# Transformer decoder block: causal self-attention, cross-attention and feed-forward with layer norms

A Trainium2 kernel in raw Bass, and a series of changes to it. Each change is traced through the code, then its result is given.

Each engine runs its own program in one block, ordered only by counting semaphores. Layer norms pass from Vector and Pool through PE transposes into PSUM banks 0 and 1 (`tp_full`), and Act copies them out (`tp_read`). Query and key projections are split into three bfloat16 parts by Act, Vector and Pool (`split_a`, `split_v`, `split_p`) and stored to DRAM. Attention then walks eight groups of four heads: PE makes scores, Act writes `exp` into three rotating `probs` slots, and Act copies and stores each group's heads (`heads_stored`). The feed-forward part works on high and low halves in `xn_r`, `hid_r` and `wf2r`, which reuse the bytes of `stacks` and `arena_p`.

## The inputs

The reference program's inputs, by name, type and shape:

~~~text
x: float32 [2, 1024, 256]
ctx_1024: float32 [2, 77, 256]
L0_xattn_Wq_s: float32 [16, 256, 16]
L0_xattn_bq_s: float32 [16, 16]
L0_xattn_Wk_s: float32 [16, 256, 16]
L0_xattn_bk_s: float32 [16, 16]
L0_xattn_Wv_s: float32 [16, 256, 16]
L0_xattn_bv_s: float32 [16, 16]
L0_xattn_W1: float32 [256, 256]
L0_xattn_b1: float32 [256]
L0_xattn_g1: float32 [256]
L0_xattn_be1: float32 [256]
L0_xattn_Wq_c: float32 [16, 256, 16]
L0_xattn_bq_c: float32 [16, 16]
L0_xattn_Wk_c: float32 [16, 256, 16]
L0_xattn_bk_c: float32 [16, 16]
L0_xattn_Wv_c: float32 [16, 256, 16]
L0_xattn_bv_c: float32 [16, 16]
L0_xattn_W2: float32 [256, 256]
L0_xattn_b2: float32 [256]
L0_xattn_g2: float32 [256]
L0_xattn_be2: float32 [256]
L0_xattn_g3: float32 [256]
L0_xattn_be3: float32 [256]
L0_xattn_Wf1: float32 [256, 1024]
L0_xattn_bf1: float32 [1024]
L0_xattn_Wf2: float32 [1024, 256]
L0_xattn_bf2: float32 [256]
~~~

## The kernel

This version passes the check below. Parts that the changes do not touch are left out, as marked.

~~~python
from contextlib import ExitStack
import concourse.bass as bass
from concourse import mybir
ALU = mybir.AluOpType
ACT = mybir.ActivationFunctionType
AX = mybir.AxisListType
F32 = mybir.dt.float32
F32R = mybir.dt.float32r
BF16 = mybir.dt.bfloat16
P = 128
B, T, C, H, D = 2, 1024, 256, 16, 16
S_CTX = 77
FF = 4 * C
EPS = 1e-5
HI, LO = 0, 1
PASSES = [(HI, HI), (HI, LO), (LO, HI)]
KC = C // P
CHUNK = 512
CT = CHUNK // P
NCH = B * T // CHUNK
TILES = T // P
GH = 4
NG = B * H // GH
GW = GH * D
PARTS = 3
QP = [0, 0, 0, 1, 1, 2]
KP = [0, 1, 2, 0, 1, 0]
ROWS = D * len(QP)
ROWS_S = ROWS + PARTS
SCALE = float(D) ** 0.5
NEG = -1e30
BANK = 512
M_BANKS = 3
S_BANKS = 3
P_SLOTS = 3
BQ_S, BK_S, BQ_C, BK_C, G1, BE1, G2, BE2, G3, BE3, BF1 = 0, 2, 4, 6, 8, 10, 12, 14, 16, 18, 20
NCOLS = 20 + FF // P
BV_S, B1, BV_C, B2, BF2 = range(5)
W1, WQ_C, W2 = 0, C, 2 * C
class Attention:
    def __init__(self, causal, keys, buffers, lead, gap, rows):
        self.causal, self.keys, self.nb = causal, keys, buffers
        self.kt = -(-keys // P)
        self.kp = min(P, keys)
        self.steps = []
        for tiles in ([[0], [1], [2], [3], [4, 5], [6, 7]] if causal else [[0]]):
            off, pieces = 0, []
            for i in tiles:
                w = T - i * P if causal else T
                pieces.append((i, T - w, w, off))
                off += w
            self.steps.append((pieces, off))
        self.n_steps = len(self.steps)
        self.units = [(ui, h, k) for ui, (_, width) in enumerate(self.steps)
                      for h in range(GH) for k in range(-(-width // BANK))]
        self.chunks = []
        for t in range(TILES):
            keys_t = (t + 1) * P if causal else keys
            for s in range(0, keys_t, BANK):
                w = min(BANK, keys_t - s)
                nh = min(BANK // w, GH)
                self.chunks += [(t, h, nh, s, w) for h in range(0, GH, nh)]
        if causal:
            ends = [max(u for u, (ui, _, _) in enumerate(self.units) if ui == step) for step in (2, 3, 5)]
            self.moves = dict(zip(("loaded", "inverted", "divided"), ((1, u) for u in ends)))
        else:
            self.moves = {"loaded": (2, 4), "inverted": (2, 7), "divided": (3, 6)}
        self.order(lead, gap, rows)
    def order(self, lead, gap, rows):
        def spread(costs):
            total, at, out = sum(costs), 0.0, []
            for c in costs:
                out.append(at / total)
                at += c
            return out
# ... lines 76 to 106 left out
    def unit_index(self, g, ui):
        return g * len(self.units) + sum(u[0] < ui for u in self.units)
    def behind(self, what, g, u):
        lag, unit = self.moves[what]
        return g - lag if g >= lag and u == unit else None
    def left(self, what):
        return range(NG - self.moves[what][0], NG)
    def step_end(self, g, u):
        ui = self.units[u][0]
        return ui if u + 1 == len(self.units) or self.units[u + 1][0] != ui else None
    def masks(self, g, ui):
        return self.kt * g + sum(len(pieces) for pieces, _ in self.steps[:ui + 1])
    def probs_slot(self, g, ui):
        return (self.n_steps * g + ui + (not self.causal)) % P_SLOTS
SELF = Attention(True, T, buffers=3, lead=1.35, gap=0.12, rows=[(6.8, 6.9, 7.15), (7.3, 7.4, 7.6)])
CROSS = Attention(False, S_CTX, buffers=5, lead=2.3, gap=0.5, rows=[(6.9, 7.0, 7.45), (7.5, 7.6, 7.99)])
SELF_EARLY = [14, 18, 22, 26, 30, 36, 44]
CROSS_EARLY = [12, 16]
def at_least(eng, sem, value):
    if not isinstance(value, int) or value > 0:
        eng.wait_ge(sem, value)
def build(nc, x, w_qkv, w_ctx, w_mid, w_f1, w_f2, ctx_t, cols, rows, out):
    x_d = x.rearrange("b t c -> (b t) c").rearrange("(n p) c -> p n c", p=P)
    out_d = out.rearrange("b t c -> (b t) c").rearrange("(n p) c -> p n c", p=P)
    q_dram = nc.dram_tensor("q_parts", (PARTS, NG, GW, T), BF16).ap()
    k_dram = nc.dram_tensor("k_parts", (PARTS, NG, GW, T), BF16).ap()
    qc_dram = nc.dram_tensor("qc_parts", (PARTS, NG, GW, T), BF16).ap()
    heads_dram = nc.dram_tensor("heads", (2, NG, GH, 2 * D, T), F32).ap()
    recip_dram = nc.dram_tensor("recip_rows", (2, NG // 2, 2 * GH, T), F32).ap()
    kc_dram = nc.dram_tensor("kc_parts", (PARTS, NG, GW, S_CTX), BF16).ap()
    with ExitStack() as ctx:
        def sb(name, shape, dt=F32):
            return ctx.enter_context(nc.sbuf_tensor(name, shape, dt))
        def sem(name):
            return ctx.enter_context(nc.semaphore(name))
# ... lines 142 to 157 left out
        with ExitStack() as self_only:
            arena_v = self_only.enter_context(nc.sbuf_tensor("arena_v", [P, NG * TILES * GW], F32))
# ... lines 160 to 181 left out
        with ExitStack() as attention_only:
            stacks = attention_only.enter_context(nc.sbuf_tensor("stacks", [ROWS_S, 6, GH, T], BF16))
            arena_p = attention_only.enter_context(nc.sbuf_tensor("arena_p", [P, P_SLOTS * GH * T], F32))
        q_stack = stacks[:, 0:5, :, :]
        k_self = stacks[:, 3:6, :, :]
        k_ctx = stacks[:, 5, :, :].rearrange("p h t -> p (h t)")[:, 0:NG * GH * S_CTX]\
            .rearrange("p (g h t) -> p g h t", g=NG, h=GH)
        probs = arena_p[:, :].rearrange("p (s h t) -> p s h t", s=P_SLOTS, h=GH)
        wf2r = sb("wf2r", [P, 2, FF // P, C], F32R)
        hid_r = sb("hid_r", [P, 2, FF // P, CHUNK], F32R)
        xn_r = sb("xn_r", [P, 2, 2, KC, CHUNK], F32R)
        at = [4 * 1024]
        def scratch(*shape):
            n = 1
            for s in shape:
                n *= s
            a = arena_p[:, at[0]:at[0] + n]
            at[0] += n
            names = "abcd"[:len(shape)]
            if len(shape) == 1:
                return a
            return a.rearrange("p (" + " ".join(names) + ") -> p " + " ".join(names),
                               **{k: s for k, s in zip(names, shape)})
# ... lines 205 to 207 left out
        ps = ctx.enter_context(nc.psum_tensor("ps", [P, 8, 512], F32))
# ... lines 209 to 219 left out
        tp_full, tp_read = sem("tp_full"), sem("tp_read")
        ring_full = sem("ring_full")
        acc_full, acc_read = sem("acc_full"), sem("acc_read")
        split_a, split_v, split_p = sem("split_a"), sem("split_v"), sem("split_p")
        parts_out = [sem(f"parts_out{s}") for s in range(4)]
        wf1_halves, wf2_halves = sem("wf1_halves"), sem("wf2_halves")
        xn_full, xn_low = sem("xn_full"), sem("xn_low")
        hid_full, hid_done, hid_low = sem("hid_full"), sem("hid_done"), sem("hid_low")
        out_done = sem("out_done")
        class Sems:
            def __init__(self, pre, a):
                s = lambda name: sem(f"{pre}_{name}")
                self.q_in = [s(f"q_in{p}") for p in range(a.nb)]
# ... lines 233 to 254 left out
        U_KC, U_QC, U_H = 4 * NCH, 4 * NCH + 2, 4 * NCH + 2 + 2 * NCH
        def split_unit(u):
            if u < U_KC:
                n, s = divmod(u, 4)
                dst, c0 = (q_dram, BQ_S) if s < 2 else (k_dram, BK_S)
                hh = s % 2
            elif u < U_QC:
                hh = u - U_KC
                d = [kc_dram[:, 4 * b + 2 * hh:4 * b + 2 * hh + 2, :, :] for b in range(B)]
                return B * S_CTX, BK_C + hh, [(a.rearrange("p g r t -> (g r) p t"), b * S_CTX, S_CTX)
                                              for b, a in enumerate(d)]
            else:
                n, hh = divmod(u - U_QC, 2)
                dst, c0 = qc_dram, BQ_C
            b, t0 = n // 2, (n % 2) * CHUNK
            a = dst[:, 4 * b + 2 * hh:4 * b + 2 * hh + 2, :, t0:t0 + CHUNK]
            return CHUNK, c0 + hh, [(a.rearrange("p g r t -> (g r) p t"), 0, CHUNK)]
        def parts_landed(u):
            return 16 * sum(2 if U_KC <= v < U_QC else 1 for v in range(u % 4, u + 1, 4))
        def unit_bank(u):
            if u < U_KC:
                return (2, 6, 7, 2)[u % 4]
            return (2, 6)[u % 2] if u < U_H else 2 + u % 4
        block = ctx.enter_context(nc.Block())
        @block.sync
        def _(sp):
# ... lines 281 to 307 left out
            def attention(a, s, lo, hi=None):
                def load_shift(g):
                    sp.wait_ge(s.max_read, a.use_at["shift", g] + 1)
                    for k in range(PARTS):
                        n = GH * TILES
                        dst = q_stack[ROWS + k:ROWS + k + 1, g % a.nb, :, :]
                        sp.dma_start(dst.rearrange("o h (i t) -> o (h i) t", t=P), shift_t[k * n:(k + 1) * n, :])\
                            .then_inc(s.shift_in[g % a.nb], 16)
                def load_heads(g):
                    if g % 2 == 0:
                        return
                    sp.wait_ge(s.heads_stored, 16 * (g + 1))
                    at_least(sp, s.heads_done, g // 2)
                    src = heads_dram[0 if a.causal else 1, g - 1:g + 1].rearrange("g h r t -> (g h) r t")
                    sp.dma_start(sums[:, :], src[:, D, :].rearrange("h (s c) -> h s c", c=sums.shape[1]))\
                        .then_inc(s.heads_in, 16)
                    sp.dma_start(heads_out[:, g // 2, :], src[:, 0:D, :]).then_inc(s.heads_in, 16)
                def spread_recips(g):
                    if g % 2 == 0:
                        return
                    sp.wait_ge(s.recips_done, g // 2 + 1)
                    dst = recip_dram[0 if a.causal else 1, g // 2]
                    sp.dma_start(dst.rearrange("h (s c) -> (h s) c", c=sums.shape[1]), sums[:, :])\
                        .then_inc(s.recips_stored, 16)
                    sp.wait_ge(s.recips_stored, 16 * (g // 2 + 1))
                    at_least(sp, s.heads_done, g // 2)
                    sp.dma_start(recips[:, :], dst.rearrange("h (o t) -> h o t", o=1).to_broadcast([2 * GH, D, T]))\
                        .then_inc(s.recips_in, 16)
                for op, *what in a.pe[lo:hi]:
                    if op == "m" and a.uses[what[0]][0] == "shift":
                        load_shift(a.uses[what[0]][1])
                    if op == "score" and a.behind("loaded", *what) is not None:
                        load_heads(a.behind("loaded", *what))
                    if op == "score" and a.behind("inverted", *what) is not None:
                        spread_recips(a.behind("inverted", *what))
                    if a.causal and op == "score" and what[0] == NG - 1 and a.step_end(*what) == 1:
                        sp.wait_ge(S1.v_set, NG)
                        sp.dma_start(wf1, w_f1.rearrange("(k p) n -> p k n", p=P)).then_inc(ff_in, 16)
                        sp.dma_start(wf2, w_f2.rearrange("(k p) n -> p k n", p=P)).then_inc(ff_in, 16)
                    if op == "score" and what[1] + 1 == len(a.units):
                        if what[0] + a.nb < NG:
                            load_stacks(a, s, what[0] + a.nb)
                        if a.causal and what[0] == NG - 3:
                            sp.wait_ge(S1.scores, len(a.units) * (NG - 2))
                            load_blocks(kc_dram, k_ctx.rearrange("p g h t -> p (g h) t"), KP, slice(0, NG), S2.k_in)
                if hi is None:
                    for g in range(NG):
                        if g in a.left("loaded"):
                            load_heads(g)
                        if g in a.left("inverted"):
                            spread_recips(g)
            def wait_parts(units):
                for slot in range(4):
                    sp.wait_ge(parts_out[slot], parts_landed(max(u for u in range(units) if u % 4 == slot)))
            for u in range(U_QC):
                if u == 2 * NCH:
                    wait_parts(2 * NCH)
# ... lines 365 to 391 left out
        def _(pool):
            c = [0]
            def made(ins, n=1):
                ins.then_inc(consts, 1)
                c[0] += 1
            made(pool.memset(identf[:, :], 0.0))
            made(pool.memset(identb[:, :], 0.0))
            made(pool.memset(maskb[:, :], 0.0))
            made(pool.memset(neghalf[:, :], -0.5))
            pool.wait_ge(consts, 4)
            for m in (identf, identb):
                made(pool.affine_select(out=m[:, :], in_=m[:, :], compare_op=ALU.not_equal, fill=1.0, base=0,
                                        pattern=[[-1, P]], channel_multiplier=1))
            made(pool.affine_select(out=maskb[:, :], in_=maskb[:, :], compare_op=ALU.is_ge, fill=NEG, base=0,
                                    pattern=[[-1, P]], channel_multiplier=1))
            def ln_root(k):
                pool.wait_ge(ln_var, k + 1)
                pool.tensor_scalar(veps[:, k % 2, :], mean_var[:, k % 2, :, 1], EPS, None, ALU.add)\
                    .then_inc(ln_veps, 1)
                pool.wait_ge(ln_veps, k + 1)
                pool.tensor_tensor(rstd[:, k % 2, :], veps[:, k % 2, :], neghalf[:, :], ALU.pow)\
                    .then_inc(ln_rstd, 1)
            def add_bias(k):
                n = k % NCH
                r = (B1, B2, BF2)[k // NCH]
                pool.wait_ge(ln_done, CT * (k + 1))
                if k == 0:
                    pool.wait_ge(row_in, 16)
                for j in range(CT):
                    xt = xs[:, n * CT + j, :]
                    ins = pool.tensor_tensor(xt, xt, row[:, r, :], ALU.add)
                ins.then_inc(bias_added, 1)
            def third_parts(*units):
                for u in units:
                    width, _, _ = split_unit(u)
                    p = parts[:, u % 4, :, 0:width]
                    pool.wait_ge(split_v, 2 * u + 2)
                    pool.tensor_tensor(p[:, 2, :], rest[:, u % 2, 0:width], p[:, 1, :], ALU.subtract)\
                        .then_inc(split_p, 1)
            def weight_halves(high, low, w, done):
                pool.tensor_copy(high, w).then_inc(done, 1)
                pool.wait_ge(done, 1)
                pool.tensor_tensor(low, w, high, ALU.subtract).then_inc(done, 1)
            def attention(a, s, lo=0, hi=None):
                def set_v(g):
                    pool.wait_ge(acc_read, 2 * a_at["v", 1 + 2 * (g // (NG // B))] + 2 if a.causal
                                 else 2 * a_at["vc", 0] + 2)
                    if a.causal:
                        at_least(pool, s.pv, a.n_steps * (g - 2))
                        src = v_self[:, g, :, :].rearrange("p i (h d) -> p i h d", d=D)
                        dst = v_group[:, g % 3, :, :, 0:D]
                    else:
                        src = v_ctx[:, :, :].rearrange("p g (h d) -> p g h d", d=D)
                        dst = v_group[0:S_CTX, 0, :, :, 0:D]
                    pool.tensor_copy(dst, src).then_inc(s.v_set, 1)
                def split_shift(g):
                    pool.wait_ge(s.maxima, g + 1)
                    m = max_a[:, g % 2, :, :].rearrange("p h i -> p (h i)")
                    base = 5 * g
                    pool.tensor_scalar(neg_m[:, :], m, -1.0, None, ALU.mult).then_inc(s.shift_step, 1)
                    pool.wait_ge(s.shift_step, base + 1)
                    pool.tensor_copy(shift[:, 0, :], neg_m[:, :]).then_inc(s.shift_step, 1)
                    pool.wait_ge(s.shift_step, base + 2)
                    pool.tensor_tensor(neg_r[:, :], neg_m[:, :], shift[:, 0, :], ALU.subtract)\
                        .then_inc(s.shift_step, 1)
                    pool.wait_ge(s.shift_step, base + 3)
                    pool.tensor_copy(shift[:, 1, :], neg_r[:, :]).then_inc(s.shift_step, 1)
                    pool.wait_ge(s.shift_step, base + 4)
                    pool.tensor_tensor(shift[:, 2, :], neg_r[:, :], shift[:, 1, :], ALU.subtract)\
                        .then_inc(s.shift_step, 1)
                def mask(g, ui):
                    pool.wait_ge(s.exps, a.unit_index(g, ui + 1))
                    for i, q0, w, off in a.steps[ui][0]:
                        blk = probs[:, a.probs_slot(g, ui), :, off:off + P]
                        pool.affine_select(out=blk, in_=blk, compare_op=ALU.is_ge, fill=0.0, base=0,
                                           pattern=[[0, GH], [1, P]], channel_multiplier=-1).then_inc(s.masked, 1)
                if lo == 0:
                    set_v(0)
                for op, *what in a.pe[lo:hi]:
                    if op == "m" and a.uses[what[0]] == ("chunk", a.uses[what[0]][1], len(a.chunks) - 1):
                        g = a.uses[what[0]][1]
                        split_shift(g)
                        if not a.causal and g in (NG - 5, NG - 4):
                            add_bias(NCH + 2 + g - (NG - 5))
                        if not a.causal and g == NG - 1:
                            pool.wait_ge(ff_in, 32)
                            weight_halves(*wf1r, wf1, wf1_halves)
                    if op == "norm":
                        ln_root((NCH if a.causal else 2 * NCH) + what[0])
                    if op == "score" and a.causal and a.step_end(*what) is not None:
                        mask(what[0], a.step_end(*what))
                        if a.step_end(*what) == 0 and what[0] + 1 < NG:
                            set_v(what[0] + 1)
            made(pool.memset(v_group[:, :, :, :, D:32], 1.0))
            for k in range(3):
                ln_root(k)
            add_bias(0)
            add_bias(1)
            third_parts(*range(0, 4))
            ln_root(3)
            third_parts(*range(4, 8))
            add_bias(2)
            third_parts(*range(8, 12))
            add_bias(3)
            pool.wait_ge(bias_added, NCH)
            made(pool.memset(k_self[ROWS:ROWS_S, :, :, :], 1.0))
            pool.wait_ge(consts, 9)
            third_parts(*range(12, U_QC))
            attention(SELF, S1)
            add_bias(NCH)
            add_bias(NCH + 1)
            third_parts(*range(U_QC, U_QC + 4))
# ... lines 504 to 508 left out
            attention(CROSS, S2, CROSS_EARLY[1])
            pool.wait_ge(S2.pv, CROSS.n_steps * NG)
            weight_halves(wf2r[:, HI], wf2r[:, LO], wf2, wf2_halves)
            add_bias(2 * NCH)
# ... lines 513 to 517 left out
        def _(act):
            def copy_norm(k):
                i, p = k, k % 2
                gcol, bcol = ((G1, BE1), (G2, BE2), (G3, BE3))[k // NCH]
                for kc in range(KC):
                    act.wait_ge(tp_full, 2 * i + kc + 1)
                    if kc == 0 and 2 <= k < NCH:
                        act.wait_ge(acc_full, 2 * a_at["v", k - 2] + 2)
                    if kc == 0 and NCH + 2 <= k < 2 * NCH:
                        act.wait_ge(ring_full, U_QC + 2 * (k - NCH - 2) + 2)
                    if kc == 0 and 2 * NCH + 2 <= k:
                        act.wait_ge(ring_full, U_H + 8 * (k - 2 * NCH - 2) + 8)
                        act.wait_ge(xn_low, KC * (k - 2 * NCH - 1))
                    if k >= 2 * NCH:
                        nc.scalar.activation(xn_r[:, HI, p, kc, :], ps[:, kc, :], ACT.Identity,
                                             scale=col[:, gcol + kc:gcol + kc + 1],
                                             bias=col[:, bcol + kc:bcol + kc + 1]).then_inc(xn_full, 1)
                    nc.scalar.activation(xn_t[:, p, kc, :], ps[:, kc, :], ACT.Identity,
                                         scale=col[:, gcol + kc:gcol + kc + 1],
                                         bias=col[:, bcol + kc:bcol + kc + 1]).then_inc(tp_read, 1)
            def split(u):
                width, c, _ = split_unit(u)
                src = ps[:, unit_bank(u), 0:width]
                act.wait_ge(ring_full, u + 1)
                at_least(act, split_v, 2 * (u - 2) + 1)
                nc.scalar.activation(full[:, u % 2, 0:width], src, ACT.Identity, bias=col[:, c:c + 1])\
                    .then_inc(split_a, 1)
                if u >= 4:
                    act.wait_ge(parts_out[u % 4], parts_landed(u - 4))
                nc.scalar.activation(parts[:, u % 4, 0, 0:width], src, ACT.Identity, bias=col[:, c:c + 1])\
                    .then_inc(split_a, 1)
            def attention(a, s):
                def exp(g, u):
                    ui, h, k = a.units[u]
                    unit, width = len(a.units) * g + u, a.unit_width(u)
                    if u == 0 or a.units[u - 1][0] != ui:
                        at_least(act, s.pv, a.n_steps * g + ui - P_SLOTS + 1)
                    act.wait_ge(s.scores, unit + 1)
                    nc.scalar.activation(probs[0:a.kp, a.probs_slot(g, ui), h, k * BANK:k * BANK + width],
                                         ps[0:a.kp, unit % S_BANKS, 0:width], ACT.Exp, scale=SCALE)\
                        .then_inc(s.exps, 1)
                def copy_out(g):
                    act.wait_ge(s.pv, a.n_steps * (g + 1))
                    at_least(act, s.heads_stored, 16 * g)
                    nc.scalar.activation(out_t[:, :], out_region, ACT.Copy).then_inc(s.out_copied, 1)
                def store_out(g):
                    act.wait_ge(s.out_copied, g + 1)
                    act.dma_start(heads_dram[0 if a.causal else 1, g].rearrange("h r t -> (h r) t"), out_t[:, :])\
                        .then_inc(s.heads_stored, 16)
                copied = None
                for op, *what in a.pe:
                    if op == "score":
                        exp(*what)
                        if copied is not None:
                            store_out(copied)
                            copied = None
                    if op == "score" and a.step_end(*what) == 0 and what[0]:
                        copied = what[0] - 1
                        copy_out(copied)
                if copied is not None:
                    store_out(copied)
                if not a.causal:
                    copy_norm(2 * NCH)
                copy_out(NG - 1)
                store_out(NG - 1)
            act.wait_ge(col_in, 16)
            for k in range(NCH):
                copy_norm(k)
                if k:
                    for u in range(4):
                        split(4 * (k - 1) + u)
            for u in range(4):
                split(4 * (NCH - 1) + u)
            for u in range(2):
                split(U_KC + u)
            act.wait_ge(split_p, U_QC)
            act.wait_ge(acc_full, 2 * a_at["vc", 0] + 2)
            act.wait_ge(tp_full, 2 * NCH)
            attention(SELF, S1)
            copy_norm(NCH)
            copy_norm(NCH + 1)
            for n in range(NCH):
                if n >= 2:
                    copy_norm(NCH + n)
                for u in range(2):
                    split(U_QC + 2 * n + u)
            act.wait_ge(split_p, U_H)
            act.wait_ge(ring_full, U_H)
            attention(CROSS, S2)
            def hidden(n):
                if n:
                    act.wait_ge(acc_full, 2 * a_at["f", n - 1] + 2)
                for f in range(FF // P):
                    u = U_H + n * (FF // P) + f
                    act.wait_ge(ring_full, u + 1)
                    nc.scalar.activation(hid_r[:, HI, f, :], ps[:, 2 + u % 4, :], ACT.Relu,
                                         bias=col[:, BF1 + f:BF1 + f + 1]).then_inc(hid_full, 1)
                    at_least(act, hid_low, u - U_H - 1)
                    nc.scalar.activation(full[:, u % 2, :], ps[:, 2 + u % 4, :], ACT.Relu,
                                         bias=col[:, BF1 + f:BF1 + f + 1]).then_inc(hid_done, 1)
            for n in range(NCH):
                if n:
                    copy_norm(2 * NCH + n)
                hidden(n)
        @block.tensor
        def _(pe):
            def turn_norm(k):
                i, p = k, k % 2
                pe.wait_ge(ln_done, CT * (k + 1))
                for kc in range(KC):
                    at_least(pe, tp_read, 2 * (i - 1) + kc + 1)
                    for j in range(CT):
                        ins = nc.tensor.transpose(ps[:, kc, j * P:(j + 1) * P], xn[:, p, j, kc * P:(kc + 1) * P],
                                                  identf[:, :])
                    ins.then_inc(tp_full, 1)
            def ring_free(u):
                if u < U_KC:
                    n, c = divmod(u, 4)
                    if c in (1, 2) and n:
                        pe.wait_ge(acc_read, 2 * a_at["v", n - 1] + c)
                    elif c == 3 or c == 0 and n:
                        pe.wait_ge(split_a, 2 * (u - 3 if c else u - 1) + 2)
                elif u < U_QC:
                    if u == U_KC:
                        pe.wait_ge(split_a, 2 * U_KC)
                    else:
                        pe.wait_ge(acc_read, 2 * a_at["v", NCH - 1] + 1)
                elif u < U_H:
                    n, hh = divmod(u - U_QC, 2)
                    if hh and n >= 2:
                        pe.wait_ge(acc_read, 2 * a_at["w", 2 * NCH - 1] + 1)
                    if n:
                        pe.wait_ge(split_a, 2 * (u - 2) + 2)
                elif u - 4 >= U_H:
                    pe.wait_ge(hid_done, u - 4 - U_H + 1)
            def project(u, k, weights, rhs, width):
                ring_free(u)
                for kc in range(KC):
                    ins = nc.tensor.matmul(ps[:, unit_bank(u), 0:width], weights(kc), rhs(kc),
                                           start=(kc == 0), stop=(kc == KC - 1))
                ins.then_inc(ring_full, 1)
            def rows_product(key, lhs_t, rhs, n_k):
                i = a_at[key]
                for half in range(2):
                    at_least(pe, acc_read, 2 * (i - 1) + half + 1)
                    if key[0] == "v":
                        pe.wait_ge(split_a, 2 * (4 * key[1] + 1 + half) + 2)
                    if half == 0 and key == ("w", NCH + 2):
                        pe.wait_ge(split_a, 2 * (U_QC + 3) + 2)
                    for j in (2 * half, 2 * half + 1):
                        for k in range(n_k):
                            ins = nc.tensor.matmul(acc[:, j, :], lhs_t(k, j), rhs(k), start=(k == 0),
                                                   stop=(k == n_k - 1))
                    ins.then_inc(acc_full, 1)
            def qkv(n):
                p = n % 2
                if n == 0:
                    pe.wait_ge(wqkv_in, 16)
                pe.wait_ge(tp_read, 2 * n + 2)
                for s in range(4):
                    project(4 * n + s, n, lambda kc: wqkv[:, kc, s * P:(s + 1) * P],
                            lambda kc: xn_t[:, p, kc, :], CHUNK)
                    if n == NCH - 1:
                        attention(SELF, S1, SELF_EARLY[s], SELF_EARLY[s + 1])
                rows_product(("v", n), lambda k, j: xn_t[:, p, k, j * P:(j + 1) * P],
                             lambda k: wqkv[:, k, 2 * C:3 * C], KC)
            def context():
                pe.wait_ge(ctx_in, 32)
                for hh in range(2):
                    project(U_KC + hh, 0, lambda kc: wctx[:, kc, hh * P:(hh + 1) * P], lambda kc: ctxt[:, kc, :],
                            B * S_CTX)
                i = a_at["vc", 0]
                pe.wait_ge(acc_read, 2 * i)
                pe.wait_ge(split_a, 2 * U_QC)
                for b in range(B):
                    for kc in range(KC):
                        ins = nc.tensor.matmul(acc[0:S_CTX, 2 * b, :], ctxt[:, kc, b * S_CTX:(b + 1) * S_CTX],
                                               wctx[:, kc, C:2 * C], start=(kc == 0), stop=(kc == KC - 1))
                    ins.then_inc(acc_full, 1)
            def attention(a, s, lo, hi=None):
                def k_rows(n, g, h, lo, hi):
                    return (k_self[0:n, g % a.nb, h, lo:hi] if a.causal else k_ctx[0:n, g, h, lo:hi])
                def chunk(use, g, c):
                    t, h0, nh, s0, w = a.chunks[c]
                    if c == 0:
                        pe.wait_ge(s.q_in[g % a.nb], 16 * len(QP) * (1 + a.causal) * (g // a.nb + 1))
                        if g == 0 and not a.causal:
                            pe.wait_ge(s.k_in, 16 * len(KP))
# ... lines 706 to 799 left out
            def qc(n):
                k = NCH + n
                pe.wait_ge(tp_read, 2 * k + 2)
                for hh in range(2):
                    project(U_QC + 2 * n + hh, k, lambda kc: wmid[:, kc, WQ_C + hh * P:WQ_C + (hh + 1) * P],
                            lambda kc: xn_t[:, k % 2, kc, :], CHUNK)
# ... lines 806 to 813 left out
            qc(2)
            attention(CROSS, S2, 0, CROSS_EARLY[0])
            turn_norm(NCH + 3)
            attention(CROSS, S2, CROSS_EARLY[0], CROSS_EARLY[1])
            qc(3)
            pe.wait_ge(split_a, 2 * U_H)
            attention(CROSS, S2, CROSS_EARLY[1], -1)
            pe.wait_ge(S2.exps, NG * len(CROSS.units))
            turn_norm(2 * NCH)
            attention(CROSS, S2, -1)
            pe.wait_ge(S2.max_read, len(CROSS.uses))
            pe.wait_ge(wf1_halves, 2)
            def feed_out(n):
                pe.wait_ge(hid_low, (FF // P) * (n + 1))
                if n == 0:
                    pe.wait_ge(wf2_halves, 2)
                    pe.wait_ge(S2.out_copied, NG)
                terms = [(k, hw, hx) for k in range(FF // P) for hx, hw in PASSES]
                rows_product(("f", n), lambda t, j: hid_r[:, terms[t][2], terms[t][0], j * P:(j + 1) * P],
                             lambda t: wf2r[:, terms[t][1], terms[t][0], :], len(terms))
            def hidden(n):
                k = 2 * NCH + n
                pe.wait_ge(xn_low, KC * (n + 1))
                for f in range(FF // P):
                    u = U_H + n * (FF // P) + f
                    ring_free(u)
                    terms = [(kc, hw, hx) for kc in range(KC) for hw, hx in PASSES]
                    for i, (kc, hw, hx) in enumerate(terms):
                        ins = nc.tensor.matmul(ps[:, 2 + u % 4, :], wf1r[hw][:, kc, f * P:(f + 1) * P],
                                               xn_r[:, hx, k % 2, kc, :], start=(i == 0),
                                               stop=(i == len(terms) - 1))
                    ins.then_inc(ring_full, 1)
            for n in range(NCH):
                hidden(n)
                if n + 1 < NCH:
                    turn_norm(2 * NCH + n + 1)
                feed_out(n)
                if n + 2 < NCH:
                    heads_product(2 * NCH + n + 2, S2, W2)
        @block.vector
        def _(dve):
            def ln_sums(k):
                n, p = k % NCH, k % 2
                at_least(dve, ln_var, k)
                at_least(dve, ln_done, CT * (k - 1))
                for j in range(CT):
                    nc.vector.bn_stats(stats[:, j, :], xs[:, n * CT + j, :]).then_inc(ln_stats, 1)
                dve.wait_ge(ln_stats, CT * (k + 1))
                for j in range(CT):
                    ins = nc.vector.bn_aggr(mean_var[:, p, j, :], stats[:, j, :])
                ins.then_inc(ln_var, 1)
            def ln_apply(k):
                n, p = k % NCH, k % 2
                dve.wait_ge(ln_rstd, k + 1)
                if 2 <= k < NCH or NCH + 2 <= k < 2 * NCH or 2 * NCH + 2 <= k:
                    dve.wait_ge(tp_full, 2 * (k - 2) + 2)
                for j in range(CT):
                    nc.vector.tensor_scalar(xn[:, p, j, :], xs[:, n * CT + j, :], mean_var[:, p, j, 0:1],
                                            rstd[:, p, j:j + 1], ALU.subtract, ALU.mult).then_inc(ln_done, 1)
            def split(u):
                width, _, _ = split_unit(u)
                p, f = parts[:, u % 4, :, 0:width], full[:, u % 2, 0:width]
                r = rest[:, u % 2, 0:width]
                dve.wait_ge(split_a, 2 * u + 2)
                at_least(dve, split_p, u - 1)
                nc.vector.tensor_tensor(r, f, p[:, 0, :], ALU.subtract).then_inc(split_v, 1)
                dve.wait_ge(split_v, 2 * u + 1)
                nc.vector.tensor_copy(p[:, 1, :], r).then_inc(split_v, 1)
# ... lines 882 to 900 left out
            def attention(a, s, lo, hi=None):
                def chunk(use, g, c):
                    t, h0, nh, s0, w = a.chunks[c]
                    p = g % 2
                    if c == 0:
                        at_least(dve, s.shift_step, 5 * (g - 2) + 1)
                        at_least(dve, s.maxima, g - 1)
                    dst = max_b[:, p, h0:h0 + nh, t - 4:t - 3] if s0 else max_a[:, p, h0:h0 + nh, t:t + 1]
                    nc.vector.tensor_reduce(dst, m_bank(use)[:, 0:nh * w].rearrange("p (h w) -> p h w", h=nh),
                                            AX.X, ALU.max).then_inc(s.max_read, 1)
                    if c + 1 == len(a.chunks):
                        dve.wait_ge(s.max_read, use + 1)
                        late = max_a[:, p, :, 4:8]
                        nc.vector.tensor_tensor(late, late, max_b[:, p, :, :] if a.causal else late, ALU.max)\
                            .then_inc(s.maxima, 1)
                def shift_rows(use, g):
                    if g:
                        dve.wait_ge(s.shift_in[(g - 1) % a.nb], 16 * PARTS * ((g - 1) // a.nb + 1))
                    src = m_bank(use).bitcast(BF16)[0:PARTS * GH * TILES, 0:P]
                    nc.vector.tensor_copy(shift_t[:, :], src).then_inc(s.max_read, 1)
                def rows(use, n, half):
                    norm = (NCH if a.causal else 2 * NCH) + n
                    dve.wait_ge(bias_added, norm - NCH + 1)
                    add_half(m_bank(use).rearrange("p (j c) -> p j c", c=C), n, half).then_inc(s.max_read, 1)
                    if half:
                        dve.wait_ge(s.max_read, use + 1)
                        ln_sums(norm)
                def invert_sums(g):
                    if g % 2 == 0:
                        return
                    dve.wait_ge(s.heads_in, 32 * (g // 2 + 1))
                    nc.vector.reciprocal(sums[:, :], sums[:, :]).then_inc(s.recips_done, 1)
                def divide_heads(g):
                    if g % 2 == 0:
                        return
                    dve.wait_ge(s.recips_in, 16 * (g // 2 + 1))
                    o = heads_out[:, g // 2, :]
                    nc.vector.tensor_tensor(o, o, recips[:, :], ALU.mult).then_inc(s.heads_done, 1)
                for op, *what in a.pe[lo:hi]:
                    if op == "score" and a.behind("inverted", *what) is not None:
                        invert_sums(a.behind("inverted", *what))
                    if op == "score" and a.behind("divided", *what) is not None:
                        divide_heads(a.behind("divided", *what))
                    if op == "norm":
                        ln_apply((NCH if a.causal else 2 * NCH) + what[0])
                    if op != "m":
                        continue
                    use = what[0]
                    kind, *of = a.uses[use]
                    dve.wait_ge(s.max_full, use + 1)
                    {"chunk": chunk, "shift": shift_rows, "rows": rows}[kind](use, *of)
                return invert_sums, divide_heads
            for n in range(3):
                dve.wait_ge(x_in[n], 16)
                ln_sums(n)
                ln_apply(n)
            dve.wait_ge(row_in, 16)
            for n in range(3):
                for u in range(4):
                    split(4 * n + u)
                add_v(n)
                if n == 0:
                    dve.wait_ge(x_in[3], 16)
                    ln_sums(3)
                    ln_apply(3)
# ... lines 966 to 973 left out
            for b in range(B):
                dve.wait_ge(acc_full, 2 * a_at["vc", 0] + b + 1)
                nc.vector.tensor_tensor(v_ctx[:, 4 * b:4 * b + 4, :],
                                        acc[0:S_CTX, 2 * b, :].rearrange("p (g c) -> p g c", g=4),
                                        row[0:S_CTX, BV_C, :].rearrange("p (g c) -> p g c", g=4), ALU.add)\
                    .then_inc(acc_read, 1)
            invert_sums, divide_heads = attention(SELF, S1, SELF_EARLY[5])
            dve.wait_ge(S1.pv, SELF.n_steps * NG)
            split(U_QC)
            invert_sums(NG - 1)
# ... lines 984 to 990 left out
            for u in range(4, 6):
                split(U_QC + u)
            attention(CROSS, S2, 0, CROSS_EARLY[1])
            for u in range(6, 8):
                split(U_QC + u)
            invert_sums, divide_heads = attention(CROSS, S2, CROSS_EARLY[1])
            def xn_low_half(n):
                k = 2 * NCH + n
                for kc in range(KC):
                    dve.wait_ge(tp_read, 2 * k + kc + 1)
                    nc.vector.tensor_tensor(xn_r[:, LO, k % 2, kc, :], xn_t[:, k % 2, kc, :],
                                            xn_r[:, HI, k % 2, kc, :], ALU.subtract).then_inc(xn_low, 1)
            def hidden_low_halves(n, fs):
                for f in fs:
                    u = n * (FF // P) + f
                    dve.wait_ge(hid_done, u + 1)
                    nc.vector.tensor_tensor(hid_r[:, LO, f, :], full[:, (U_H + u) % 2, :], hid_r[:, HI, f, :],
                                            ALU.subtract).then_inc(hid_low, 1)
            xn_low_half(0)
            for n in range(NCH):
# ... lines 1011 to 1028 left out
def kernel(x, ctx_1024, **w):
# ... lines 1030 to 1051 left out
    args = [nc.dram_tensor(f"in_{k}", v.shape, mybir.dt.from_np(v.dtype), kind="ExternalInput").ap()
            for k, v in arrays.items()]
    out = nc.dram_tensor("out", (B, T, C), F32, kind="ExternalOutput").ap()
# ... lines 1055 to 1058 left out
~~~

## The check

Each version is built for the chip and then run in the instruction-level simulator with its race detector on. The run must end, and the outputs must be finite and agree with the reference within bounds. A version can fail by a data race (a PSUM bank conflict among them), a semaphore race, a deadlock, NaN or inf, wrong values, a read of memory that it has not written, or a refusal by the build. The simulator fills memory that was never written with NaN and refuses most reads of bytes that still belong to an earlier tile.

## Change 1, to the kernel above

This one passes the check and is taken as given; a later change starts from it.

~~~diff
--- before.py
+++ after.py
@@ -190,6 +190,8 @@
         wf2r = sb("wf2r", [P, 2, FF // P, C], F32R)
         hid_r = sb("hid_r", [P, 2, FF // P, CHUNK], F32R)
         xn_r = sb("xn_r", [P, 2, 2, KC, CHUNK], F32R)
+        sb("scratch_place", [P, 4 * 1024])
+        wqkv_r = sb("wqkv_r", [P, 2, KC, 3 * C], F32R)
         at = [4 * 1024]
         def scratch(*shape):
             n = 1
@@ -650,11 +652,11 @@
                         pe.wait_ge(split_a, 2 * (u - 2) + 2)
                 elif u - 4 >= U_H:
                     pe.wait_ge(hid_done, u - 4 - U_H + 1)
-            def project(u, k, weights, rhs, width):
+            def project(u, k, weights, rhs, width, n_terms=KC):
                 ring_free(u)
-                for kc in range(KC):
-                    ins = nc.tensor.matmul(ps[:, unit_bank(u), 0:width], weights(kc), rhs(kc),
-                                           start=(kc == 0), stop=(kc == KC - 1))
+                for t in range(n_terms):
+                    ins = nc.tensor.matmul(ps[:, unit_bank(u), 0:width], weights(t), rhs(t),
+                                           start=(t == 0), stop=(t == n_terms - 1))
                 ins.then_inc(ring_full, 1)
             def rows_product(key, lhs_t, rhs, n_k):
                 i = a_at[key]
~~~

## Change 2, on top of change 1

~~~diff
--- before.py
+++ after.py
@@ -225,6 +225,7 @@
         split_a, split_v, split_p = sem("split_a"), sem("split_v"), sem("split_p")
         parts_out = [sem(f"parts_out{s}") for s in range(4)]
         wf1_halves, wf2_halves = sem("wf1_halves"), sem("wf2_halves")
+        wqkv_halves, xn_low_a = sem("wqkv_halves"), sem("xn_low_a")
         xn_full, xn_low = sem("xn_full"), sem("xn_low")
         hid_full, hid_done, hid_low = sem("hid_full"), sem("hid_done"), sem("hid_low")
         out_done = sem("out_done")
@@ -485,13 +486,23 @@
                         if a.step_end(*what) == 0 and what[0] + 1 < NG:
                             set_v(what[0] + 1)
             made(pool.memset(v_group[:, :, :, :, D:32], 1.0))
-            for k in range(3):
-                ln_root(k)
+            def low_half(k):
+                for kc in range(KC):
+                    pool.wait_ge(tp_read, 2 * k + kc + 1)
+                    pool.tensor_tensor(xn_r[:, LO, k % 2, kc, :], xn_t[:, k % 2, kc, :], xn_r[:, HI, k % 2, kc, :],
+                                       ALU.subtract).then_inc(xn_low_a, 1)
+            ln_root(0)
+            ln_root(1)
+            low_half(0)
+            ln_root(2)
+            low_half(1)
             add_bias(0)
+            third_parts(*range(0, 4))
+            low_half(2)
+            ln_root(3)
             add_bias(1)
-            third_parts(*range(0, 4))
-            ln_root(3)
             third_parts(*range(4, 8))
+            low_half(3)
             add_bias(2)
             third_parts(*range(8, 12))
             add_bias(3)
@@ -530,7 +541,9 @@
                     if kc == 0 and 2 * NCH + 2 <= k:
                         act.wait_ge(ring_full, U_H + 8 * (k - 2 * NCH - 2) + 8)
                         act.wait_ge(xn_low, KC * (k - 2 * NCH - 1))
-                    if k >= 2 * NCH:
+                    if kc == 0 and 2 <= k < NCH:
+                        act.wait_ge(xn_low_a, KC * (k - 1))
+                    if k >= 2 * NCH or k < NCH:
                         nc.scalar.activation(xn_r[:, HI, p, kc, :], ps[:, kc, :], ACT.Identity,
                                              scale=col[:, gcol + kc:gcol + kc + 1],
                                              bias=col[:, bcol + kc:bcol + kc + 1]).then_inc(xn_full, 1)
@@ -582,6 +595,8 @@
                     copy_norm(2 * NCH)
                 copy_out(NG - 1)
                 store_out(NG - 1)
+            act.wait_ge(wqkv_in, 16)
+            nc.scalar.activation(wqkv_r[:, HI], wqkv, ACT.Copy).then_inc(wqkv_halves, 1)
             act.wait_ge(col_in, 16)
             for k in range(NCH):
                 copy_norm(k)
@@ -956,6 +971,10 @@
                 dve.wait_ge(x_in[n], 16)
                 ln_sums(n)
                 ln_apply(n)
+                if n == 0:
+                    dve.wait_ge(wqkv_halves, 1)
+                    nc.vector.tensor_tensor(wqkv_r[:, LO], wqkv, wqkv_r[:, HI], ALU.subtract)\
+                        .then_inc(wqkv_halves, 1)
             dve.wait_ge(row_in, 16)
             for n in range(3):
                 for u in range(4):
~~~

The change fills `wqkv_r` and `xn_r` with high and low halves during the first norms, while the projections still read `wqkv` and `xn_t`. Two things are to be checked: whether Pool's new order of `ln_root`, `low_half`, `add_bias` and `third_parts` leaves every wait reachable, and whether all accesses to `xn_r` and `wqkv_r` end before `exp` writes `probs` over those bytes.

`low_half(k)` waits for `tp_read` up to 2k + 2, from Act's `copy_norm(k)`, and stands behind `ln_root(k)`. Act runs `copy_norm(1)`, `(2)` and `(3)` before its splits of units 0, 4 and 8; Pool puts `low_half(1)`, `(2)` and `(3)` before `third_parts` of the same units. `copy_norm(2)` and `copy_norm(3)` wait for `xn_low_a` 2 and 4, supplied by `low_half(0)` and `low_half(1)`, ahead of every `third_parts`. `ln_root(3)` needs `ln_sums(3)`, which follows Vector's `split(3)`; `third_parts` 0 to 3 already stand before it. Each `add_bias(k)` follows `ln_root(k)`. Vector's wait for `wqkv_halves` 1 is met by Act's copy into `wqkv_r[:, HI]`, which stands first on Act behind `wqkv_in`. Every wait is reachable.

`wf2r` and `hid_r` take 16,384 + 32,768 bytes, the size of `stacks`, so `xn_r` lies on `probs` slot 0 and `wqkv_r` on slot 2. Act awaits `split_p` 18 before `attention(SELF, S1)`. That increment follows all of `low_half` on Pool, whose cores are strict FIFO each. Its `split_v` 36 follows Vector's subtraction on a strict FIFO queue. Act's high halves were awaited through `tp_read` and `wqkv_halves`, so no access is left.

Verdict: it passes the check.

Result: the version passed the check.

## Change 3, to the kernel above

~~~diff
--- before.py
+++ after.py
@@ -37,6 +37,7 @@
 NCOLS = 20 + FF // P
 BV_S, B1, BV_C, B2, BF2 = range(5)
 W1, WQ_C, W2 = 0, C, 2 * C
+COPY_AT = -1
 class Attention:
     def __init__(self, causal, keys, buffers, lead, gap, rows):
         self.causal, self.keys, self.nb = causal, keys, buffers
@@ -61,10 +62,11 @@
                 nh = min(BANK // w, GH)
                 self.chunks += [(t, h, nh, s, w) for h in range(0, GH, nh)]
         if causal:
-            ends = [max(u for u, (ui, _, _) in enumerate(self.units) if ui == step) for step in (2, 3, 5)]
-            self.moves = dict(zip(("loaded", "inverted", "divided"), ((1, u) for u in ends)))
+            ends = [max(u for u, (ui, _, _) in enumerate(self.units) if ui == step) for step in (2, 3, 3, 5)]
+            self.moves = dict(zip(("loaded", "inverted", "spread", "divided"), ((1, u) for u in ends)))
+            self.moves["copied"] = (1, GH * 2 + COPY_AT)
         else:
-            self.moves = {"loaded": (2, 4), "inverted": (2, 7), "divided": (3, 6)}
+            self.moves = {"copied": (1, 7), "loaded": (2, 4), "inverted": (2, 7), "spread": (2, 7), "divided": (3, 6)}
         self.order(lead, gap, rows)
     def order(self, lead, gap, rows):
         def spread(costs):
@@ -117,7 +119,7 @@
     def masks(self, g, ui):
         return self.kt * g + sum(len(pieces) for pieces, _ in self.steps[:ui + 1])
     def probs_slot(self, g, ui):
-        return (self.n_steps * g + ui + (not self.causal)) % P_SLOTS
+        return (self.n_steps * g + ui) % P_SLOTS
 SELF = Attention(True, T, buffers=3, lead=1.35, gap=0.12, rows=[(6.8, 6.9, 7.15), (7.3, 7.4, 7.6)])
 CROSS = Attention(False, S_CTX, buffers=5, lead=2.3, gap=0.5, rows=[(6.9, 7.0, 7.45), (7.5, 7.6, 7.99)])
 SELF_EARLY = [14, 18, 22, 26, 30, 36, 44]
@@ -322,13 +324,17 @@
                     sp.dma_start(sums[:, :], src[:, D, :].rearrange("h (s c) -> h s c", c=sums.shape[1]))\
                         .then_inc(s.heads_in, 16)
                     sp.dma_start(heads_out[:, g // 2, :], src[:, 0:D, :]).then_inc(s.heads_in, 16)
-                def spread_recips(g):
+                def store_recips(g):
                     if g % 2 == 0:
                         return
                     sp.wait_ge(s.recips_done, g // 2 + 1)
                     dst = recip_dram[0 if a.causal else 1, g // 2]
                     sp.dma_start(dst.rearrange("h (s c) -> (h s) c", c=sums.shape[1]), sums[:, :])\
                         .then_inc(s.recips_stored, 16)
+                def spread_recips(g):
+                    if g % 2 == 0:
+                        return
+                    dst = recip_dram[0 if a.causal else 1, g // 2]
                     sp.wait_ge(s.recips_stored, 16 * (g // 2 + 1))
                     at_least(sp, s.heads_done, g // 2)
                     sp.dma_start(recips[:, :], dst.rearrange("h (o t) -> h o t", o=1).to_broadcast([2 * GH, D, T]))\
@@ -339,7 +345,9 @@
                     if op == "score" and a.behind("loaded", *what) is not None:
                         load_heads(a.behind("loaded", *what))
                     if op == "score" and a.behind("inverted", *what) is not None:
-                        spread_recips(a.behind("inverted", *what))
+                        store_recips(a.behind("inverted", *what))
+                    if op == "score" and a.behind("spread", *what) is not None:
+                        spread_recips(a.behind("spread", *what))
                     if a.causal and op == "score" and what[0] == NG - 1 and a.step_end(*what) == 1:
                         sp.wait_ge(S1.v_set, NG)
                         sp.dma_start(wf1, w_f1.rearrange("(k p) n -> p k n", p=P)).then_inc(ff_in, 16)
@@ -355,6 +363,8 @@
                         if g in a.left("loaded"):
                             load_heads(g)
                         if g in a.left("inverted"):
+                            store_recips(g)
+                        if g in a.left("spread"):
                             spread_recips(g)
             def wait_parts(units):
                 for slot in range(4):
@@ -571,15 +581,12 @@
                         if copied is not None:
                             store_out(copied)
                             copied = None
-                    if op == "score" and a.step_end(*what) == 0 and what[0]:
-                        copied = what[0] - 1
+                    if op == "score" and a.behind("copied", *what) is not None:
+                        copied = a.behind("copied", *what)
                         copy_out(copied)
-                if copied is not None:
-                    store_out(copied)
-                if not a.causal:
-                    copy_norm(2 * NCH)
-                copy_out(NG - 1)
-                store_out(NG - 1)
+                for g in a.left("copied"):
+                    copy_out(g)
+                    store_out(g)
             act.wait_ge(col_in, 16)
             for k in range(NCH):
                 copy_norm(k)
@@ -616,8 +623,7 @@
                     nc.scalar.activation(full[:, u % 2, :], ps[:, 2 + u % 4, :], ACT.Relu,
                                          bias=col[:, BF1 + f:BF1 + f + 1]).then_inc(hid_done, 1)
             for n in range(NCH):
-                if n:
-                    copy_norm(2 * NCH + n)
+                copy_norm(2 * NCH + n)
                 hidden(n)
         @block.tensor
         def _(pe):
@@ -817,10 +823,8 @@
             attention(CROSS, S2, CROSS_EARLY[0], CROSS_EARLY[1])
             qc(3)
             pe.wait_ge(split_a, 2 * U_H)
-            attention(CROSS, S2, CROSS_EARLY[1], -1)
+            attention(CROSS, S2, CROSS_EARLY[1])
             pe.wait_ge(S2.exps, NG * len(CROSS.units))
-            turn_norm(2 * NCH)
-            attention(CROSS, S2, -1)
             pe.wait_ge(S2.max_read, len(CROSS.uses))
             pe.wait_ge(wf1_halves, 2)
             def feed_out(n):
@@ -843,6 +847,7 @@
                                                xn_r[:, hx, k % 2, kc, :], start=(i == 0),
                                                stop=(i == len(terms) - 1))
                     ins.then_inc(ring_full, 1)
+            turn_norm(2 * NCH)
             for n in range(NCH):
                 hidden(n)
                 if n + 1 < NCH:
@@ -994,6 +999,7 @@
             for u in range(6, 8):
                 split(U_QC + u)
             invert_sums, divide_heads = attention(CROSS, S2, CROSS_EARLY[1])
+            dve.wait_ge(S2.pv, CROSS.n_steps * NG)
             def xn_low_half(n):
                 k = 2 * NCH + n
                 for kc in range(KC):
~~~

The change schedules `copy_out` and `spread_recips` through `moves`, drops the CROSS offset in `probs_slot`, and runs norm `2 * NCH` after CROSS attention. Two things are to be checked: whether `copy_norm(2 * NCH)` writes `xn_r` only after the last read of the `probs` bytes under it, and whether `store_out` runs for every copied group so that `heads_stored` reaches each count awaited.

`copy_norm(2 * NCH)` now runs on Act after `attention(CROSS, S2)`. The last copy of that call is `copy_out(7)`, which first waits for `s.pv` of 1 * 8, so every `probs` slot has been read before `xn_r` is written.

For CROSS, `copied` is (1, 7), and a group has GH * 2 = 8 units, so unit 7 is its last. At score (g, 7) Act runs `copy_out(g - 1)`; `store_out` follows only when a later score op finds `copied` set. For g = 1 to 6, score (g + 1, 0) does this: groups 0 to 5 are stored, 6 * 16 = 96 on `heads_stored`. Score (7, 7) copies group 6, no score follows, and the store after the loop is deleted. `a.left("copied")` is range(7, 8), so Act goes on to `copy_out(7)`, which requires 16 * 7 = 112.

Only Act's own `store_out` raises that count, and Act is the engine waiting. SP's `load_heads(7)` waits for 128, and the PE's `hidden(0)` waits for `xn_low`, which needs `copy_norm(8)` behind the stopped Act. This is a deadlock.

Verdict: it deadlocks.

Result: the version deadlocked.

~~~text
DeadlockException: Deadlock detected!
simulate(): machine quiescent with 65 timeline(s) still parked — deadlock:
  core 0 I-2050: parked on SemWait { wait: SyncWait { sync_type: semaphore, id: 181, ant_name: Some("cross_heads_stored"), wait_mode: sem_ge_imm, wait_value: Some(112), wait_reg: None }, receive_overhead_ns: 8 }
  core 0 I-2052: parked on DeviceAcquire { device: Engine { engine: Activation, component: WAIT_STAGE }, role: OTHER, parts: DeviceParts { mask: 65535, mode: 0 } }
  core 0 I-418: parked on SemWait { wait: SyncWait { sync_type: semaphore, id: 181, ant_name: Some("cross_heads_stored"), wait_mode: sem_ge_imm, wait_value: Some(128), wait_reg: None }, receive_overhead_ns: 0 }
  core 0 I-5262: parked on DeviceAcquire { device: Engine { engine: PE, component: WAIT_STAGE }, role: OTHER, parts: DeviceParts { mask: 65535, mode: 0 } }
[cut]
~~~

## Change 4, on top of change 2

~~~diff
--- before.py
+++ after.py
@@ -414,16 +414,17 @@
                 pool.wait_ge(ln_veps, k + 1)
                 pool.tensor_tensor(rstd[:, k % 2, :], veps[:, k % 2, :], neghalf[:, :], ALU.pow)\
                     .then_inc(ln_rstd, 1)
-            def add_bias(k):
+            def add_bias(k, tiles=range(CT)):
                 n = k % NCH
                 r = (B1, B2, BF2)[k // NCH]
                 pool.wait_ge(ln_done, CT * (k + 1))
-                if k == 0:
+                if k < NCH:
                     pool.wait_ge(row_in, 16)
-                for j in range(CT):
+                for j in tiles:
                     xt = xs[:, n * CT + j, :]
                     ins = pool.tensor_tensor(xt, xt, row[:, r, :], ALU.add)
-                ins.then_inc(bias_added, 1)
+                if CT - 1 in tiles:
+                    ins.then_inc(bias_added, 1)
             def third_parts(*units):
                 for u in units:
                     width, _, _ = split_unit(u)
@@ -485,6 +486,8 @@
                         mask(what[0], a.step_end(*what))
                         if a.step_end(*what) == 0 and what[0] + 1 < NG:
                             set_v(what[0] + 1)
+                        elif what[0] * CT + a.step_end(*what) - 1 < NCH * CT and a.step_end(*what) <= CT:
+                            add_bias(what[0], [a.step_end(*what) - 1])
             made(pool.memset(v_group[:, :, :, :, D:32], 1.0))
             def low_half(k):
                 for kc in range(KC):
@@ -496,17 +499,13 @@
             low_half(0)
             ln_root(2)
             low_half(1)
-            add_bias(0)
             third_parts(*range(0, 4))
             low_half(2)
             ln_root(3)
-            add_bias(1)
             third_parts(*range(4, 8))
             low_half(3)
-            add_bias(2)
             third_parts(*range(8, 12))
-            add_bias(3)
-            pool.wait_ge(bias_added, NCH)
+            pool.wait_ge(split_p, 12)
             made(pool.memset(k_self[ROWS:ROWS_S, :, :, :], 1.0))
             pool.wait_ge(consts, 9)
             third_parts(*range(12, U_QC))
@@ -971,10 +970,6 @@
                 dve.wait_ge(x_in[n], 16)
                 ln_sums(n)
                 ln_apply(n)
-                if n == 0:
-                    dve.wait_ge(wqkv_halves, 1)
-                    nc.vector.tensor_tensor(wqkv_r[:, LO], wqkv, wqkv_r[:, HI], ALU.subtract)\
-                        .then_inc(wqkv_halves, 1)
             dve.wait_ge(row_in, 16)
             for n in range(3):
                 for u in range(4):
~~~

The change spreads `add_bias` over the steps of SELF attention, makes the `k_self` memset wait on `split_p`, and removes the Vector write of `wqkv_r[:, LO]`. Two things are to be checked: whether each tile of `xs` gets its bias exactly once before `bias_added` admits `rows`, and whether no remaining wait or read depends on the removed write or its `wqkv_halves` increment.

In the SELF loop, `a.step_end(*what) <= CT` keeps steps 1 to 4 for the `elif`, and `what[0] * CT + a.step_end(*what) - 1 < NCH * CT` keeps groups 0 to 3; step 0 of group 7 gives 27 and is excluded. That makes 16 calls, one per tile, and the four early calls are deleted. Only tile 3 increments, so `bias_added` is g + 1 after chunk g. Tiles 0 to 2 are ahead on Pool, where each core is strict FIFO and completion needs all eight cores. `rows` for norm `NCH + n` awaits n + 1. The `k_self` memset stays enclosed: `split_p` 12 is the completion of `third_parts(11)` just before it, and `consts` 9 is its own.

In the version it starts from, `qkv` awaits `wqkv_in` and reads `wqkv` and `xn_t`. The only wait on `wqkv_halves` and the only read of `wqkv_r` stood in the removed Vector lines. What remains is Act's copy into `wqkv_r[:, HI]` and its single increment, which nothing awaits; `exp` overwrites those bytes behind Act's wait for `split_p` 18, which follows, through `split_v`, the `split_a` increments that come after the copy on Act.

Verdict: it passes the check.

Result: the version passed the check.
